# A change to a kernel

A Trainium2 kernel in raw Bass. Each change is traced through the code before it is run; then its result is given, and at the end why.

## The kernel

This version passes the check below. Parts that the changes do not touch are left out, as marked.

~~~python
from contextlib import ExitStack
import concourse.bass as bass
from concourse import mybir
F32 = mybir.dt.float32
I32 = mybir.dt.int32
U8 = mybir.dt.uint8
BF16 = mybir.dt.bfloat16
F16 = mybir.dt.float16
ALU = mybir.AluOpType
ACT = mybir.ActivationFunctionType
AX_X = mybir.AxisListType.X
P = 128
RPP = 4
GROUP = P * RPP
UNIT = 2 * GROUP
CPB = 4
BLOCK = P * CPB
BIG = 1e30
# ... lines 19 to 29 left out
    def at(self, r, n):
        before = len([x for x in self.rounds if x < r]) * self.per_round
        return (n + before) * self.step + (self.step == 1)
def gnn_kernel(nc, io, out):
    N = io["x"].shape[0]
    E = io["src"].shape[0]
    D = io["x"].shape[1]
    EDIM = io["edge_attr_10"].shape[1]
    HEADS, HDIM = io["L2_gnn_att"].shape
    assert D == P and HEADS * HDIM == D
    Stage.every = []
    UNITS = N // UNIT
    TAILP = (N - UNITS * UNIT - GROUP) // RPP
    assert UNITS * UNIT + GROUP + TAILP * RPP == N and 0 < TAILP <= P
    BLOCKS = -(-E // BLOCK)
    BLOCKS += BLOCKS % 2
    PAIRS = BLOCKS // 2
# ... lines 47 to 54 left out
    SAGE, GAT, TR = "sage", "gat", "tr"
# ... lines 56 to 63 left out
    ROUNDS = [
# ... lines 65 to 74 left out
    R_GAT, R_TR, R_OUT = 6, 7, 8
# ... lines 76 to 83 left out
    ln_rounds = sorted(tails["norm_ln"] + tails["relu_ln"] + tails["gat"] + [R_OUT])
    res_rounds = sorted(tails["norm_ln"] + tails["relu_ln"] + tails["gat"])
    with ExitStack() as ctx:
        def sb(name, shape, dt=F32):
            return ctx.enter_context(nc.sbuf_tensor(name, shape, dt))
        def sb2(name, shape, dt=F32):
            return [sb(f"{name}{k}", shape, dt) for k in range(2)]
        def sem(name):
            return ctx.enter_context(nc.semaphore(name))
        def edge_stage(name, rounds, step=1):
            return Stage([sem(f"{name}{k}") for k in range(2)], rounds, PAIRS, step)
        def unit_stage(name, rounds, step=1):
            return Stage([sem(f"{name}{k}") for k in range(2)], rounds, UNITS + 1, step)
# ... lines 97 to 124 left out
        bn_work = sb("bn_work", [P, 8])
# ... lines 126 to 149 left out
        before_f, after_f = sb("before_f", [BLOCKS, 1]), sb("after_f", [BLOCKS, 1])
        carry_col, carry_row = sb("carry_col", [BLOCKS, 1]), sb("carry_row", [1, BLOCKS + 1])
# ... lines 152 to 161 left out
        before_ones, rest_ones = sb("before_ones", [P, P], BF16), sb("rest_ones", [P, P], BF16)
        all_ones, no_ones = sb("all_ones", [P, P], BF16), sb("no_ones", [P, P], BF16)
        place_f = sb("place_f", [P, CPB])
        place_idx, rec_rows = sb2("place_idx", [P, CPB], I32), sb2("rec_rows", [P, CPB, REC])
        g_idx = sb2("g_idx", [P, 2 * CPB], I32)
        s_idx = sb2("s_idx", [P, CPB], I32)
        gath = sb2("gath", [P, CPB, P])
        gath_d = sb2("gath_d", [P, CPB, P])
        run = sb2("run", [P, BLOCK])
        y_rows = sb2("y_rows", [P, CPB, P])
        seg_max, den, num = sb2("seg_max", [P, BLOCK]), sb2("den", [P, BLOCK]), run
        gsrc_t = sb2("gsrc_t", [P, BLOCK])
        attr = sb2("attr", [P, CPB, EDIM])
        attr_t = sb2("attr_t", [EDIM, BLOCK])
        wt_bc = sb2("wt_bc", [P, BLOCK])
        start_neg = sb2("start_neg", [P, BLOCK + 1])
        logit_raw = sb2("logit_raw", [P, BLOCK])
        logit = sb2("logit", [P, BLOCK])
        gdst_t = prod = logit
        full_max = sb2("full_max", [P, BLOCK])
        msg = full_max
        expd = sb2("expd", [P, BLOCK])
        carry = sb2("carry", [P, 4])
        den_inv = sb2("den_inv", [P, 2, CPB * HEADS])
        h_in, agg_in, res_in = sb2("h_in", [P, RPP, P]), sb2("agg_in", [P, RPP, P]), sb2("res_in", [P, RPP, P])
        h_t = sb2("h_t", [P, RPP, P])
        total, t2 = sb2("total", [P, RPP, P]), sb2("t2", [P, RPP, P])
        t1, sq = ([zeros[:, (2 * n + k) * GROUP:(2 * n + k + 1) * GROUP].rearrange("p (j f) -> p j f", j=RPP)
# ... lines 190 to 196 stand in the diff
        ht_bank = [ctx.enter_context(nc.psum_tensor(f"ht_bank{k}", [P, GROUP], F32)) for k in range(2)]
        o_bank = [ctx.enter_context(nc.psum_tensor(f"o_bank{k}", [P, GROUP], F32)) for k in range(2)]
        filled, loaded, prep, prep_pe, prep_act, prep_pool = (sem(n) for n in ("filled", "loaded", "prep", "prep_pe", "prep_act", "prep_pool"))
        zeroed, keep_out, keep_in, padded, tables_done = (sem(n) for n in ("zeroed", "keep_out", "keep_in", "padded", "tables_done"))
        key_ready = sem("key_ready")
        ends_in = sem("ends_in")
# ... lines 203 to 217 left out
        gidx_ready = Stage([sem(f"gidx_ready{q}") for q in range(2)], all_edges, PAIRS + 1)
# ... lines 219 to 247 left out
        ss_ready = unit_stage("ss_ready", norm_rounds)
        nrm_ready = unit_stage("nrm_ready", norm_rounds)
        t1_ready = unit_stage("t1_ready", t1_rounds)
        t2_ready = unit_stage("t2_ready", ln_rounds)
        var_ready = unit_stage("var_ready", ln_rounds)
        sd_ready = unit_stage("sd_ready", ln_rounds)
        gvar_ready = unit_stage("gvar_ready", tails["gat"])
        gsd_ready = unit_stage("gsd_ready", tails["gat"])
        grs_ready = unit_stage("grs_ready", tails["gat"])
        gln_ready = unit_stage("gln_ready", tails["gat"])
        rs_ready = unit_stage("rs_ready", ln_rounds)
        out_ready = unit_stage("out_ready", all_store)
# ... lines 260 to 262 left out
        fetched = sem("fetched")
# ... lines 264 to 273 left out
            def done(self, instruction):
                self.mark(instruction)
                self.wait()
            def end(self):
                assert self.n == self.per
        def unit_rows(t):
            return t[0:UNITS * UNIT].rearrange("(u h p j) f -> u h p (j f)", h=2, p=P, j=RPP)
        def group_dram(t, u, s):
            if isinstance(u, int):
                first = u * UNIT + s * GROUP
                p = width(u, s)
                return t[first:first + p * RPP].rearrange("(p j) f -> p (j f)", j=RPP)
            return unit_rows(t)[bass.ds(u, 1), s].rearrange("o p f -> (o p) f")
        def width(u, s):
            return TAILP if isinstance(u, int) and u == UNITS and s == 1 else P
        def flat(t, p=P):
            return t[0:p].rearrange("p j f -> p (j f)")
        def bc_rows(t, p):
            return t[0:p].unsqueeze(1).to_broadcast([p, RPP, P])
        def order(r):
            return 1 if ROUNDS[r][0] == GAT else 0
        def schedule(eng, r, edge_pair, before_units, unit):
            end = unit_end[order(r)]
            with eng.Fori(0, PAIRS - 1) as i:
                edge_pair(i)
                before_units(i)
                lo = eng.value_load(end[0:1, bass.ds(i, 1)], min_val=0, max_val=UNITS - 3)
                hi = eng.value_load(end[0:1, bass.ds(i + 1, 1)], min_val=0, max_val=UNITS - 3)
                with eng.If(lo < hi):
                    with eng.Fori(lo, hi) as u:
                        unit(u)
            edge_pair(PAIRS - 1)
            before_units(PAIRS)
            lo = eng.value_load(end[0:1, PAIRS - 1:PAIRS], min_val=0, max_val=UNITS - 3)
            with eng.Fori(lo, UNITS - 2) as u:
                unit(u)
# ... lines 310 to 319 stand in the diff
        at_zero = len(big_zero) * P * 16
        while at_zero < N:
            big_zero.append((at_zero, min(P, (N - at_zero) // RPP), RPP))
            at_zero += big_zero[-1][1] * RPP
# ... lines 324 to 330 left out
        def _(sp):
            sp.wait_ge(filled, FILLS)
            dst, src = io["dst"], io["src"]
            def load(to, of):
                sp.dma_start(to, of).then_inc(loaded, 16)
# ... lines 336 to 362 left out
            for t in range(2):
                if t == 1:
                    for n in range(2):
                        for q in range(2):
                            sp.wait_ge(rec_out[q], (n + 1) * PAIRS * CPB * 16)
# ... lines 368 to 382 left out
            for r in range(NR):
                kind, tail, h_of, res_of, _, _, _, _ = ROUNDS[r]
# ... lines 385 to 390 left out
                def edge_pair(i, r=r, kind=kind):
                    if kind == GAT:
# ... lines 393 to 396 left out
                    if kind == TR and not (isinstance(i, int) and i == PAIRS - 1):
# ... lines 398 to 403 left out
                def before_units(i, r=r):
                    for q in range(2):
                        sp.wait_ge(scattered[q], scattered.at(r, i))
                    sp.sem_inc(sp_turn, 1)
                def load_h(u, r=r, h_of=h_of):
                    for s in range(2):
                        sp.wait_ge(htp_ready[s], htp_ready.at(r, u))
                        sp.sem_inc(sp_turn, 1)
                        sp.dma_start(flat(h_in[s], width(u, s)), group_dram(h_of, u, s)).then_inc(h_loaded[s], 16)
                def unit(u, r=r, res_of=res_of):
                    for s in range(2):
                        sp.wait_ge(sum_ready[s], sum_ready.at(r, u))
                        sp.sem_inc(sp_turn, 1)
                        sp.dma_start(flat(agg_in[s], width(u, s)), group_dram(agg[order(r)], u, s)).then_inc(agg_loaded[s], 16)
                    if res_of is not None:
                        for s in range(2):
                            sp.wait_ge(t2_ready[s], t2_ready.at(r, u))
                            sp.sem_inc(sp_turn, 1)
                            sp.dma_start(flat(res_in[s], width(u, s)), group_dram(res_of, u, s)).then_inc(res_loaded[s], 16)
                    if not isinstance(u, int) or u + 2 <= UNITS:
                        load_h(u + 2)
                if kind == TR:
                    load_attr(0)
                load_h(0)
                load_h(1)
                schedule(sp, r, edge_pair, before_units, unit)
            r = R_OUT
# ... lines 431 to 437 stand in the diff
                    sp.dma_start(flat(agg_in[s], width(u, s)), group_dram(node_x, u, s)).then_inc(agg_loaded[s], 16)
                if not isinstance(u, int) or u + 2 <= UNITS:
                    load_h(u + 2, r, node_a)
            load_h(0, r, node_a)
            load_h(1, r, node_a)
            out_units(sp, out_unit)
        @block.gpsimd
        def _(pool):
# ... lines 446 to 457 left out
            for n in range(2):
                with pool.Fori(0, PAIRS) as i:
                    for q in range(2):
                        pool.wait_ge(slot_ready[q], n * PAIRS + i + 2)
# ... lines 462 to 467 left out
            for r in range(NR):
                kind, _, h_of, _, _, _, _, _ = ROUNDS[r]
# ... lines 470 to 472 left out
                def gathers(q, r=r, kind=kind, h_of=h_of):
# ... lines 474 to 476 left out
                    if kind == TR:
# ... lines 478 to 487 left out
                with pool.Fori(0, PAIRS - 1) as i:
                    for step, q in ((gathers, 0), (gathers, 1), (scatters, 0), (scatters, 1)) if kind != SAGE else (
# ... lines 490 to 498 left out
                for q in range(2):
                    pool.wait_ge(sidx_ready[q], sidx_ready.at(r, PAIRS))
                    pool.wait_ge(y_ready[q], y_ready.at(r, PAIRS))
                    scatters(q)
        @block.tensor
        def _(pe):
# ... lines 505 to 514 left out
            def transposed(tables, semaphore):
                for t, bank in tables:
                    for k in range(CPB):
                        last = pe.transpose(bank[:, k * BLOCKS:(k + 1) * BLOCKS], t[:, k * P:(k + 1) * P],
                                            ident[0:BLOCKS, 0:BLOCKS])
                last.then_inc(semaphore, 1)
# ... lines 521 to 524 left out
            for t in range(2):
# ... lines 526 to 531 left out
                for n in range(2):
# ... lines 533 to 540 left out
                    for m in range(2):
                        for first in range(0, width_n, P):
                            last = min(first + P, width_n)
# ... lines 544 to 578 left out
            for r in range(NR):
                kind, tail = ROUNDS[r][0:2]
                def sage_pair(i, r=r):
                    for q in range(2):
                        pe.wait_ge(gathered[q], gathered.at(r, i + 1))
                        pe.wait_ge(run_ready[q], run_ready.at(r, i))
                        for k in range(CPB):
                            last = pe.transpose(pe_bank[q][:, k * P:(k + 1) * P], gath[q][:, k, :], ident[:])
                        last.then_inc(gt_ready[q], 1)
                    for q in range(2):
                        pe.wait_ge(run_ready[q], run_ready.at(r, i + 1))
                        pe.wait_ge(y_ready[q], y_ready.at(r, i))
                        for k in range(CPB):
                            last = pe.matmul(pe_bank[2 + q][:, k * P:(k + 1) * P], run[q][:, k * P:(k + 1) * P],
                                             w_l[r][:], start=True, stop=True, skip_group_check=True)
                        last.then_inc(yp_ready[q], 1)
                def rows_out(i, q, r):
# ... lines 596 to 598 left out
                    for k in range(CPB):
                        last = pe.matmul(pe_bank[2 + q][:, k * HEADS:(k + 1) * HEADS], den[q][:, k * P:(k + 1) * P],
                                         head_pick[:], start=True, stop=True, skip_group_check=True)
                    last.then_inc(yp_ready[q], 1)
                def gat_front(i, r=r):
                    for q in range(2):
                        pe.wait_ge(gathered[q], gathered.at(r, i + 1))
                        pe.wait_ge(y_ready[q], y_ready.at(r, i))
                        for k in range(CPB):
                            last = pe.transpose(pe_bank[q][:, k * P:(k + 1) * P], gath[q][:, k, :], ident[:])
                        last.then_inc(gt_ready[q], 1)
# ... lines 610 to 614 left out
                def tr_front(i, r=r):
                    for q in range(2):
# ... lines 617 to 621 left out
                        for k in range(CPB):
                            last = pe.transpose(pe_bank[2 + q][:, k * P:(k + 1) * P], gath_d[q][:, k, :], ident[:])
                        last.then_inc(gt_ready[q], 1)
                    for q in range(2):
                        pe.wait_ge(extra_in[q], extra_in.at(r, i + 1))
                        pe.wait_ge(gts_ready[q], gts_ready.at(r, i + 1))
                        for k in range(CPB):
                            last = pe.transpose(pe_bank[q][0:EDIM, k * P:(k + 1) * P], attr[q][:, k, :], ident[:])
                        last.then_inc(at_ready[q], 1)
# ... lines 631 to 640 left out
                def tr_pair(i, r=r):
# ... lines 642 to 649 left out
                    if not (isinstance(i, int) and i == PAIRS - 1):
                        tr_front(i + 1)
                def front(u, r=r, tail=tail):
                    for s in range(2):
                        p = width(u, s)
                        pe.wait_ge(h_loaded[s], h_loaded.at(r, u + 1))
                        pe.wait_ge(ht_ready[s], ht_ready.at(r, u))
                        if tail == "tr" and not (isinstance(u, int) and u == 0):
                            pe.wait_ge(bn_ready[s], bn_ready.at(r, u - 1))
                        for j in range(RPP):
                            last = pe.transpose(ht_bank[s][:, j * P:j * P + p], h_in[s][0:p, j, :], ident[0:p, 0:p])
                        last.then_inc(htp_ready[s], 1)
                    for s in range(2):
                        p = width(u, s)
                        pe.wait_ge(ht_ready[s], ht_ready.at(r, u + 1))
                        pe.wait_ge(sum_ready[s], sum_ready.at(r, u))
                        pe.matmul(o_bank[s][0:p, :], ones_parts[:, 0:p], b_parts[:, r, :].unsqueeze(1).to_broadcast([3, RPP, P]),
                                  start=True, stop=False, skip_group_check=True)
                        for j in range(RPP):
                            last = pe.matmul(o_bank[s][0:p, j * P:(j + 1) * P], h_t[s][:, j, 0:p], w_r[r][:],
                                             start=False, stop=j == RPP - 1, skip_group_check=True)
                        last.then_inc(mm_ready[s], 1)
                def unit(u, r=r, tail=tail):
                    if not isinstance(u, int) or u + 1 <= UNITS:
                        front(u + 1)
                    if tail == "tr":
                        for s in range(2):
                            p = width(u, s)
                            pe.wait_ge(out_ready[s], out_ready.at(r, u + 1))
                            if not isinstance(u, int) or u + 1 <= UNITS:
                                pe.wait_ge(ht_ready[s], ht_ready.at(r, u + 2))
                            for j in range(RPP):
                                last = pe.transpose(ht_bank[s][:, j * P:j * P + p], h_out[s][0:p, j, :], ident[0:p, 0:p])
                            last.then_inc(hot_ready[s], 1)
                if kind == GAT:
                    gat_front(0)
                if kind == TR:
                    tr_front(0)
                front(0)
                schedule(pe, r, {SAGE: sage_pair, GAT: gat_pair, TR: tr_pair}[kind], lambda i: None, unit)
            r = R_OUT
            def out_front(u):
                for s in range(2):
                    p = width(u, s)
                    pe.wait_ge(h_loaded[s], h_loaded.at(r, u + 1))
                    pe.wait_ge(ht_ready[s], ht_ready.at(r, u))
                    for j in range(RPP):
                        last = pe.transpose(ht_bank[s][:, j * P:j * P + p], h_in[s][0:p, j, :], ident[0:p, 0:p])
                    last.then_inc(htp_ready[s], 1)
                for s in range(2):
                    p = width(u, s)
                    pe.wait_ge(ht_ready[s], ht_ready.at(r, u + 1))
                    pe.wait_ge(t2_ready[s], t2_ready.at(r, u))
                    for j in range(RPP):
                        last = pe.transpose(o_bank[s][0:p, j * P:(j + 1) * P], h_t[s][:, j, 0:p], ident[:])
# ... lines 705 to 711 stand in the diff
            for t, first, p, j in [(t, *z) for t in range(2) for z in big_zero]:
                act.dma_start(agg[t][first:first + p * j].rearrange("(p j) f -> p (j f)", j=j),
                              zeros[0:p, 0:j * P]).then_inc(zeroed, 16)
            for to, bank, col in ([(w0_t, pe_bank[0], 0), (w_r[R_GAT], pe_bank[0], P), (wq_t, pe_bank[1], 0),
                                                 (wk_t, pe_bank[1], P), (wv_t, pe_bank[2], 0), (w_r[R_TR], pe_bank[2], P)]):
# ... lines 717 to 720 left out
            act.activation(w_att[:], o_bank[0][:, 0:P], ACT.Copy).then_inc(prep_act, 1)
            act.activation(cols[:, C_BATT:C_BATT + 1], o_bank[0][:, P:P + 1], ACT.Copy).then_inc(prep_act, 1)
            act.wait_ge(tables_done, 1)
            for r in range(NR):
                kind, tail, _, _, h_to, _, _, _ = ROUNDS[r]
                act.wait_ge(keep_in, 16 * len([x for x in keep_loads if x <= r]))
                def sage_pair(i, r=r):
                    for q in range(2):
                        act.wait_ge(yp_ready[q], yp_ready.at(r, i + 1))
                        act.wait_ge(scattered[q], scattered.at(r, i))
                        for k in range(CPB):
                            last = act.activation(y_rows[q][:, k, :], pe_bank[2 + q][:, k * P:(k + 1) * P], ACT.Copy,
                                                  scale=inv[:, bass.ds(2 * i + q, 1), k])
                        last.then_inc(y_ready[q], 1)
                def start_marks(i, q, r):
                    act.wait_ge(shift_ready[q], shift_ready.at(r, i))
                    act.activation(start_neg[q][:, 0:BLOCK], keep[:, bass.ds((2 * i + q) * BLOCK, BLOCK)], ACT.Copy,
                                   scale=BIG, bias=-BIG).then_inc(neg_ready[q], 1)
                def exponentials(i, q, r):
                    act.wait_ge(shift_ready[q], shift_ready.at(r, i + 1))
                    act.activation(carry[q][:, 1:2], carry[q][:, 0:1], ACT.Exp)
                    act.activation(expd[q][:], expd[q][:], ACT.Exp).then_inc(exp_ready[q], 1)
                def gat_front(i, r=r):
# ... lines 744 to 749 left out
                    for q in range(2):
                        act.wait_ge(lin_ready[q], lin_ready.at(r, i + 1))
                        act.activation(logit_raw[q][:], pe_bank[q][:], ACT.Identity,
                                       bias=cols[:, C_BATT:C_BATT + 1]).then_inc(raw_ready[q], 1)
                def tr_front(i, r=r):
# ... lines 755 to 763 left out
                    for q in range(2):
                        start_marks(i, q, r)
                    for q in range(2):
                        act.wait_ge(lin_ready[q], lin_ready.at(r, i + 1))
# ... lines 768 to 775 stand in the diff
                    act.wait_ge(out_ready[s], out_ready.at(r, u + 1))
                    act.dma_start(group_dram(h_to, u, s), flat(h_out[s], width(u, s))).then_inc(stored[s], 16)
                def front(u, r=r):
                    for s in range(2):
                        p = width(u, s)
                        act.wait_ge(htp_ready[s], htp_ready.at(r, u + 1))
                        act.wait_ge(mm_ready[s], mm_ready.at(r, u))
# ... lines 783 to 790 stand in the diff
                            act.wait_ge(sum_ready[s], sum_ready.at(r, u + 1))
# ... lines 792 to 801 stand in the diff
                            act.wait_ge(sum_ready[s], sum_ready.at(r, u + 1))
                            act.wait_ge(stored[s], stored.at(r, u))
                            if tail == "tr":
                                act.wait_ge(hot_ready[s], hot_ready.at(r, u))
                            act.activation(h_out[s][0:p], total[s][0:p], ACT.Relu).then_inc(out_ready[s], 1)
                    if tail == "gat":
                        for s in range(2):
# ... lines 809 to 814 stand in the diff
                            act.activation(small[s][0:p, 1, :], small[s][0:p, 0, :], ACT.Sqrt).then_inc(gsd_ready[s], 1)
# ... lines 816 to 821 stand in the diff
                            last.then_inc(gln_ready[s], 1)
                    if tail in ("norm_ln", "relu_ln", "gat"):
                        for s in range(2):
                            roots(u, s, r)
                        for s in range(2):
                            normalised(u, s, r)
                    for s in range(2):
                        store(u, s, r, h_to)
                def roots(u, s, r):
# ... lines 831 to 860 stand in the diff
            act.wait_ge(bn_coef, 1)
            def out_front(u):
                for s in range(2):
                    p = width(u, s)
                    act.wait_ge(htp_ready[s], htp_ready.at(r, u + 1))
# ... lines 866 to 878 stand in the diff
            out_units(act, out_unit)
            for s in range(2):
                act.wait_ge(stored[s], stored.at(r, UNITS + 1))
        @block.vector
        def _(dve):
# ... lines 884 to 890 left out
            def done(instruction):
                instruction.then_inc(prep, 1)
                n[0] += 1
                dve.wait_ge(prep, n[0])
# ... lines 895 to 906 left out
            dve.memset(spark[:], 0.0)
# ... lines 908 to 915 left out
            for part in range(3):
# ... lines 917 to 920 left out
                else:
                    done(dve.scalar_tensor_tensor(b_parts[:], b_wide[:], ident[0:3, part:part + 1], b_parts[:], ALU.mult, ALU.add))
# ... lines 923 to 929 left out
            def build_tables(t):
# ... lines 931 to 940 left out
                dve.scalar_tensor_tensor(scat_f[:], scat_f[:], float(NW), key_f[:], ALU.mult, ALU.add)
# ... lines 942 to 973 left out
            for n_pass in range(2):
# ... lines 975 to 999 left out
                def place_pair(i, final):
                    for q in range(2):
                        b = 2 * i + q
                        for k in range(CPB):
                            dve.wait_ge(hot, (b + loop) * CPB + k + 1)
                            dve.wait_ge(placed, (b + n_pass * BLOCKS) * CPB + k + 1)
                            if k == 0:
                                dve.wait_ge(slot_ready[1 - q], i + q + n_pass * PAIRS + 1)
                            dve.wait_ge(ranked, (b + n_pass * BLOCKS) * CPB + k + 1)
                            dve.tensor_tensor_reduce(picked[:, 0:width_n], onehot[k][:, 0:width_n], pe_bank[2 + k % 2][:, 0:width_n],
                                                     1.0, 0.0, ALU.mult, ALU.add, place_f[:, k:k + 1]).then_inc(placed, 1)
# ... lines 1011 to 1015 left out
                        dve.wait_ge(rec_out[q], (i + n_pass * PAIRS) * CPB * 16)
# ... lines 1017 to 1034 left out
            dve.sem_inc(fetched, 1)
# ... lines 1036 to 1039 left out
            for r in range(NR):
                kind, tail = ROUNDS[r][0:2]
# ... lines 1042 to 1059 left out
                def sage_pair(i, r=r):
                    for q in range(2):
# ... lines 1062 to 1065 left out
                        dve.tensor_tensor_scan(run[q][:], keep_of(i, q), pe_bank[q][:], run[1 - q][:, BLOCK - 1:BLOCK],
                                               ALU.mult, ALU.add).then_inc(run_ready[q], 1)
                        next_scatter(i, q, r)
                def maxima(i, q, r, st, logits):
                    before = 1 - q
                    dve.wait_ge(neg_ready[q], neg_ready.at(r, i + 1))
                    st.wait()
# ... lines 1073 to 1079 left out
                def sums(i, q, r, st, values, bias_col, weighted_by):
                    before = 1 - q
                    dve.wait_ge(exp_ready[q], exp_ready.at(r, i + 1))
                    if weighted_by is not None:
                        dve.wait_ge(extra_in[q], extra_in.at(r, i + 1))
                        st.done(dve.tensor_tensor(expd[q][:], expd[q][:], weighted_by, ALU.mult))
# ... lines 1086 to 1091 left out
                    st.done(dve.scalar_tensor_tensor(msg[q][:], values, bias_col, expd[q][:], ALU.add, ALU.mult))
                    dve.wait_ge(yp_ready[q], yp_ready.at(r, i))
                    dve.tensor_tensor_scan(den[q][:], keep_of(i, q), expd[q][:], carry[q][:, 2:3], ALU.mult, ALU.add)
                    dve.tensor_tensor_scan(num[q][:], keep_of(i, q), msg[q][:], carry[q][:, 3:4], ALU.mult,
                                           ALU.add).then_inc(sums_ready[q], 1)
                def divided_rows(i, q, r, st):
                    dve.wait_ge(yp_ready[q], yp_ready.at(r, i + 1))
                    st.done(dve.tensor_scalar(den_inv[q][:, 0], pe_bank[2 + q][:, 0:CPB * HEADS], 1e-10, None, ALU.max))
                    st.done(dve.reciprocal(den_inv[q][:, 1], den_inv[q][:, 0]))
# ... lines 1101 to 1105 left out
                def gat_pair(i, r=r, base=esteps, per=eper):
                    st = Steps(dve, edge_steps, base, per, i)
                    for q in range(2):
                        next_gather(i, q, r)
                        dve.wait_ge(raw_ready[q], raw_ready.at(r, i + 1))
                        st.done(dve.scalar_tensor_tensor(logit[q][:], logit_raw[q][:], 0.2, logit_raw[q][:], ALU.mult, ALU.max))
                        maxima(i, q, r, st, logit[q][:])
                    for q in range(2):
                        dve.wait_ge(val_ready[q], val_ready.at(r, i + 1))
                        sums(i, q, r, st, pe_bank[2 + q][:], cols[:, C_B0:C_B0 + 1], wt_bc[q][:])
                    for q in range(2):
                        divided_rows(i, q, r, st)
                        next_scatter(i, q, r)
                    st.end()
                def tr_pair(i, r=r, base=esteps, per=eper):
                    st = Steps(dve, edge_steps, base, per, i)
                    for q in range(2):
                        next_gather(i, q, r)
                        dve.wait_ge(raw_ready[q], raw_ready.at(r, i + 1))
                        dve.scalar_tensor_tensor(prod[q][:], pe_bank[2 + q][:], cols[:, C_BQ:C_BQ + 1], logit_raw[q][:],
                                                 ALU.add, ALU.mult).then_inc(prod_ready[q], 1)
                    for q in range(2):
                        dve.wait_ge(score_ready[q], score_ready.at(r, i + 1))
                        maxima(i, q, r, st, pe_bank[q][:])
                    for q in range(2):
                        dve.wait_ge(val_ready[q], val_ready.at(r, i + 1))
                        sums(i, q, r, st, pe_bank[2 + q][:], cols[:, C_BV:C_BV + 1], None)
                    for q in range(2):
                        divided_rows(i, q, r, st)
                        next_scatter(i, q, r)
                    st.end()
                def statistics(st, s, p, of):
                    for j in range(RPP):
                        last = dve.bn_stats(st6[s][0:p, j, :], of[0:p, j, :])
                    st.done(last)
                    dve.sem_inc(dve_turn, 1)
# ... lines 1142 to 1157 stand in the diff
                    for s in range(2):
# ... lines 1159 to 1165 stand in the diff
                            p = width(u, s)
                            dve.wait_ge(sq_ready[s], sq_ready.at(r, u + 1))
                            dve.tensor_reduce(small[s][0:p, 0, :], sq[s][0:p], AX_X, ALU.add).then_inc(ss_ready[s], 1)
                        for s in range(2):
                            p = width(u, s)
                            dve.wait_ge(nrm_ready[s], nrm_ready.at(r, u + 1))
                            st.done(dve.tensor_scalar(small[s][0:p, 2, :], small[s][0:p, 1, :], 1e-12, None, ALU.max))
                            st.done(dve.reciprocal(small[s][0:p, 5, :], small[s][0:p, 2, :]))
                            if tail == "norm":
                                dve.wait_ge(stored[s], stored.at(r, u))
                                for j in range(RPP):
                                    last = dve.tensor_scalar(h_out[s][0:p, j, :], total[s][0:p, j, :], small[s][0:p, 5, j:j + 1],
                                                             0.0, ALU.mult, ALU.max)
                                last.then_inc(out_ready[s], 1)
# ... lines 1180 to 1185 stand in the diff
                                last.then_inc(t2_ready[s], 1)
                    if tail == "relu_ln":
                        for s in range(2):
# ... lines 1189 to 1194 stand in the diff
                        for s in range(2):
                            p = width(u, s)
                            dve.wait_ge(t1_ready[s], t1_ready.at(r, u + 1))
                            statistics(st, s, p, t1[s])
                            dve.tensor_scalar(small[s][0:p, 0, :], mv[s][0:p, :, 1], 1e-9, None, ALU.add).then_inc(gvar_ready[s], 1)
                        for s in range(2):
                            p = width(u, s)
                            dve.wait_ge(gsd_ready[s], gsd_ready.at(r, u + 1))
                            st.done(dve.reciprocal(small[s][0:p, 2, :], small[s][0:p, 1, :]))
                            dve.scalar_tensor_tensor(small2[s][0:p, 0, :], mv[s][0:p, :, 0], -1.0, small[s][0:p, 2, :],
                                                     ALU.mult, ALU.mult).then_inc(grs_ready[s], 1)
                        for s in range(2):
                            p = width(u, s)
                            dve.wait_ge(res_loaded[s], res_loaded.at(r, u + 1))
                            st.mark(dve.tensor_tensor(res_in[s][0:p], res_in[s][0:p], bc_rows(offset_bc, p), ALU.add))
                        for s in range(2):
                            p = width(u, s)
                            dve.wait_ge(gln_ready[s], gln_ready.at(r, u + 1))
                            st.done(dve.tensor_tensor(t2[s][0:p], t2[s][0:p], bc_rows(scale_bc, p), ALU.mult))
                            dve.tensor_tensor(t2[s][0:p], t2[s][0:p], res_in[s][0:p], ALU.add).then_inc(t2_ready[s], 1)
                    if tail in ("norm_ln", "relu_ln", "gat"):
                        for s in range(2):
                            dve.wait_ge(t2_ready[s], t2_ready.at(r, u + 1))
                        layer_norm(st, u, r)
                    if tail == "tr":
                        for s in range(2):
                            p = width(u, s)
                            g = 2 * u + s
                            dve.wait_ge(hot_ready[s], hot_ready.at(r, u + 1))
                            place = bn_stat[:, g, :] if isinstance(u, int) else bn_stat[:, bass.ds(g, 1), :].rearrange("p o c -> p (o c)")
                            dve.bn_stats(place, ht_bank[s][:].rearrange("p (j n) -> p j n", j=RPP)[:, :, 0:p]).then_inc(bn_ready[s], 1)
                    st.end()
                schedule(dve, r, {SAGE: sage_pair, GAT: gat_pair, TR: tr_pair}[kind], lambda i: None, unit)
                esteps += eper * PAIRS
                usteps += uper * (UNITS + 1)
            for s in range(2):
                dve.wait_ge(bn_ready[s], bn_ready.at(R_TR, UNITS + 1))
            done(dve.bn_aggr(bn_work[:, 0:2], bn_stat[:].rearrange("p g c -> p (g c)")))
            done(dve.tensor_scalar(bn_work[:, 2:3], bn_work[:, 1:2], 1e-5, None, ALU.add))
            dve.sem_inc(bn_var, 1)
            dve.wait_ge(prep_act, 10)
            done(dve.reciprocal(bn_work[:, 6:7], bn_work[:, 3:4]))
            done(dve.tensor_tensor(bn_work[:, 4:5], cols[:, C_GAMMA:C_GAMMA + 1], bn_work[:, 6:7], ALU.mult))
            done(dve.tensor_tensor(bn_work[:, 7:8], bn_work[:, 0:1], bn_work[:, 4:5], ALU.mult))
            done(dve.tensor_tensor(bn_work[:, 5:6], cols[:, C_BETA:C_BETA + 1], bn_work[:, 7:8], ALU.subtract))
# ... lines 1240 to 1256 stand in the diff
        "L0_gnn_b2_l", "L0_gnn_W2_r", "L1_gnn_Wl", "L1_gnn_Wr", "L1_gnn_b", "L2_gnn_W0", "L2_gnn_b0", "L2_gnn_W1",
        "L2_gnn_b1", "L2_gnn_att", "L2_gnn_scale", "L2_gnn_offset", "L3_gnn_Wq", "L3_gnn_bq", "L3_gnn_Wk", "L3_gnn_bk",
        "L3_gnn_Wv", "L3_gnn_bv", "L3_gnn_We", "L3_gnn_Wskip", "L3_gnn_bskip", "L3_gnn_gamma", "L3_gnn_beta"]
def kernel(**inputs):
# ... lines 1261 to 1265 left out
    for name in _INS:
        a = _np.ascontiguousarray(inputs[name])
        arrays[f"in_{name}_dram"] = a
        io[name] = nc.dram_tensor(f"in_{name}_dram", a.shape, mybir.dt.from_np(a.dtype), kind="ExternalInput").ap()
    out = nc.dram_tensor("out_0_dram", inputs["x"].shape, F32, kind="ExternalOutput").ap()
# ... lines 1271 to 1273 left out
~~~

## The check

Each version is built for the chip and then run in the instruction-level simulator with its race detector on. The run must end, and the outputs must be finite and agree with the reference within bounds. A version can fail by a data race, a semaphore race, a deadlock, NaN or inf, wrong values, a read of memory that it has not written, or a refusal by the build. The simulator fills memory that was never written with NaN and refuses most reads of bytes that still belong to an earlier tile.

## Change 1, to the kernel above

~~~diff
--- before.py
+++ after.py
@@ -190,7 +190,7 @@
                    for k in range(2)] for n in range(2))
         h_out = sb2("h_out", [P, RPP, P])
         small = sb2("small", [P, 6, RPP])
-        small2 = sb2("small2", [P, 2, RPP])
+        small2 = sb2("small2", [P, 6, RPP])
         spark = sb("spark", [1, 1])
         st6, mv = sb2("st6", [P, RPP, 6]), sb2("mv", [P, RPP, 2])
         pe_bank = [ctx.enter_context(nc.psum_tensor(f"edge_bank{k}", [P, BLOCK], F32)) for k in range(4)]
@@ -310,10 +310,12 @@
             for u in range(UNITS - 2, UNITS + 1):
                 unit(u)
         def out_units(eng, out_unit):
-            with eng.Fori(0, UNITS - 2) as u:
-                out_unit(u)
-            for u in range(UNITS - 2, UNITS + 1):
-                out_unit(u)
+            twos = (UNITS - 2) // 2
+            with eng.Fori(0, twos) as n:
+                out_unit(2 * n, 0)
+                out_unit(2 * n + 1, 1)
+            for u in range(2 * twos, UNITS + 1):
+                out_unit(u, u % 2)
         PREP_W = [("W0", pe_bank[0], 0), ("W1", pe_bank[0], P), ("Wq", pe_bank[1], 0), ("Wk", pe_bank[1], P),
                   ("Wv", pe_bank[2], 0), ("Wskip", pe_bank[2], P)]
         big_zero = [(n * P * 16, P, 16) for n in range(N // (P * 16))]
@@ -431,7 +433,7 @@
             for s in range(2):
                 sp.wait_ge(stored[s], stored.at(r, 0))
                 sp.sem_inc(sp_turn, 1)
-            def out_unit(u):
+            def out_unit(u, turn):
                 for s in range(2):
                     sp.wait_ge(t2_ready[s], t2_ready.at(r, u))
                     sp.sem_inc(sp_turn, 1)
@@ -705,7 +707,7 @@
                     last.then_inc(mm_ready[s], 1)
             pe.wait_ge(bn_coef, 1)
             out_front(0)
-            out_units(pe, lambda u: out_front(u + 1) if not isinstance(u, int) or u < UNITS else None)
+            out_units(pe, lambda u, turn: out_front(u + 1) if not isinstance(u, int) or u < UNITS else None)
         @block.scalar
         def _(act):
             act.wait_ge(filled, FILLS)
@@ -768,8 +770,12 @@
                         act.activation(logit_raw[q][:], pe_bank[q][:], ACT.Identity,
                                        bias=cols[:, C_BK:C_BK + 1]).then_inc(raw_ready[q], 1)
                 def soft_pair(i, r=r, kind=kind):
+                    if kind == GAT:
+                        fetch(ACT.Exp, 2 * i + 1)
                     for q in range(2):
                         exponentials(i, q, r)
+                    if kind == GAT:
+                        fetch(ACT.Sqrt, 2 * i + 2)
                     if not (isinstance(i, int) and i == PAIRS - 1):
                         {GAT: gat_front, TR: tr_front}[kind](i + 1)
                 def store(u, s, r, h_to):
@@ -783,8 +789,6 @@
                         act.activation(h_t[s][:, :, 0:p], ht_bank[s][:].rearrange("p (j n) -> p j n", j=RPP)[:, :, 0:p],
                                        ACT.Copy).then_inc(ht_ready[s], 1)
                 def unit(u, r=r, tail=tail, h_to=h_to):
-                    if not isinstance(u, int) or u + 1 <= UNITS:
-                        front(u + 1)
                     if tail in ("norm", "norm_ln"):
                         for s in range(2):
                             p = width(u, s)
@@ -792,10 +796,6 @@
                             act.activation(sq[s][0:p], total[s][0:p], ACT.Square).then_inc(sq_ready[s], 1)
                             if tail == "norm_ln":
                                 act.activation(t1[s][0:p], total[s][0:p], ACT.Relu).then_inc(t1_ready[s], 1)
-                        for s in range(2):
-                            p = width(u, s)
-                            act.wait_ge(ss_ready[s], ss_ready.at(r, u + 1))
-                            act.activation(small[s][0:p, 1, :], small[s][0:p, 0, :], ACT.Sqrt).then_inc(nrm_ready[s], 1)
                     if tail in ("relu", "tr"):
                         for s in range(2):
                             p = width(u, s)
@@ -809,6 +809,14 @@
                             p = width(u, s)
                             act.wait_ge(sum_ready[s], sum_ready.at(r, u + 1))
                             act.activation(t1[s][0:p], total[s][0:p], ACT.Relu).then_inc(t1_ready[s], 1)
+                    if not isinstance(u, int) or u + 1 <= UNITS:
+                        front(u + 1)
+                    if tail in ("norm", "norm_ln"):
+                        for s in range(2):
+                            p = width(u, s)
+                            act.wait_ge(ss_ready[s], ss_ready.at(r, u + 1))
+                            act.activation(small[s][0:p, 1, :], small[s][0:p, 0, :], ACT.Sqrt).then_inc(nrm_ready[s], 1)
+                    if tail == "gat":
                         for s in range(2):
                             p = width(u, s)
                             act.wait_ge(gvar_ready[s], gvar_ready.at(r, u + 1))
@@ -816,6 +824,7 @@
                         for s in range(2):
                             p = width(u, s)
                             act.wait_ge(grs_ready[s], grs_ready.at(r, u + 1))
+                            act.wait_ge(out_ready[s], out_ready.at(r, u))
                             for j in range(RPP):
                                 last = act.activation(t2[s][0:p, j, :], t1[s][0:p, j, :], ACT.Identity,
                                                       scale=small[s][0:p, 2, j:j + 1], bias=small2[s][0:p, 0, j:j + 1])
@@ -831,30 +840,28 @@
                     p = width(u, s)
                     act.wait_ge(var_ready[s], var_ready.at(r, u + 1))
                     act.activation(small[s][0:p, 4, :], small[s][0:p, 3, :], ACT.Sqrt).then_inc(sd_ready[s], 1)
-                def normalised(u, s, r):
+                def normalised(u, s, r, of=t2, turn=0):
                     p = width(u, s)
                     act.wait_ge(rs_ready[s], rs_ready.at(r, u + 1))
                     act.wait_ge(stored[s], stored.at(r, u))
                     for j in range(RPP):
-                        last = act.activation(h_out[s][0:p, j, :], t2[s][0:p, j, :], ACT.Identity,
-                                              scale=small[s][0:p, 5, j:j + 1], bias=small2[s][0:p, 1, j:j + 1])
+                        last = act.activation(h_out[s][0:p, j, :], of[s][0:p, j, :], ACT.Identity,
+                                              scale=small2[s][0:p, 2 + 2 * turn, j:j + 1],
+                                              bias=small2[s][0:p, 3 + 2 * turn, j:j + 1])
                     last.then_inc(out_ready[s], 1)
                 def fetch(function, before):
                     act.wait_ge(fetched, before + 1)
                     act.activation(spark[:], spark[:], function).then_inc(fetched, 1)
-                def before_units(i, kind=kind):
-                    if kind == GAT:
-                        fetch(ACT.Sqrt, PAIRS if isinstance(i, int) else i + 1)
                 if r == 0:
                     act.wait_ge(zeroed, ZERO_DMAS * 16)
                     fetch(ACT.Sqrt, 0)
                 if kind == TR:
-                    fetch(ACT.Exp, PAIRS + 1)
+                    fetch(ACT.Exp, 2 * PAIRS + 1)
                     tr_front(0)
                 if kind == GAT:
                     gat_front(0)
                 front(0)
-                schedule(act, r, sage_pair if kind == SAGE else soft_pair, before_units, unit)
+                schedule(act, r, sage_pair if kind == SAGE else soft_pair, lambda i: None, unit)
             act.wait_ge(bn_var, 1)
             act.activation(bn_work[:, 3:4], bn_work[:, 2:3], ACT.Sqrt).then_inc(prep_act, 1)
             r = R_OUT
@@ -866,13 +873,13 @@
                     act.wait_ge(mm_ready[s], mm_ready.at(r, u))
                     act.activation(h_t[s][:, :, 0:p], ht_bank[s][:].rearrange("p (j n) -> p j n", j=RPP)[:, :, 0:p],
                                    ACT.Identity, scale=bn_work[:, 4:5], bias=bn_work[:, 5:6]).then_inc(ht_ready[s], 1)
-            def out_unit(u):
+            def out_unit(u, turn):
                 if not isinstance(u, int) or u < UNITS:
                     out_front(u + 1)
                 for s in range(2):
                     roots(u, s, r)
                 for s in range(2):
-                    normalised(u, s, r)
+                    normalised(u, s, r, (t2, total)[turn], turn)
                 for s in range(2):
                     store(u, s, r, out)
             out_front(0)
@@ -1142,16 +1149,17 @@
                     for j in range(RPP):
                         last = dve.bn_aggr(mv[s][0:p, j, :], st6[s][0:p, j, :])
                     st.done(last)
-                def layer_norm(st, u, r):
+                def layer_norm(st, u, r, of=t2, turn=0):
                     for s in range(2):
                         p = width(u, s)
-                        statistics(st, s, p, t2[s])
+                        statistics(st, s, p, of[s])
                         dve.tensor_scalar(small[s][0:p, 3, :], mv[s][0:p, :, 1], LN_EPS, None, ALU.add).then_inc(var_ready[s], 1)
                     for s in range(2):
                         p = width(u, s)
+                        scale = small2[s][0:p, 2 + 2 * turn, :]
                         dve.wait_ge(sd_ready[s], sd_ready.at(r, u + 1))
-                        st.done(dve.reciprocal(small[s][0:p, 5, :], small[s][0:p, 4, :]))
-                        dve.scalar_tensor_tensor(small2[s][0:p, 1, :], mv[s][0:p, :, 0], -1.0, small[s][0:p, 5, :],
+                        st.done(dve.reciprocal(scale, small[s][0:p, 4, :]))
+                        dve.scalar_tensor_tensor(small2[s][0:p, 3 + 2 * turn, :], mv[s][0:p, :, 0], -1.0, scale,
                                                  ALU.mult, ALU.mult).then_inc(rs_ready[s], 1)
                 def unit(u, r=r, tail=tail, base=usteps, per=uper):
                     st = Steps(dve, unit_steps, base, per, u)
@@ -1159,7 +1167,8 @@
                         p = width(u, s)
                         dve.wait_ge(mm_ready[s], mm_ready.at(r, u + 1))
                         dve.wait_ge(agg_loaded[s], agg_loaded.at(r, u + 1))
-                        dve.wait_ge(out_ready[s], out_ready.at(r, u))
+                        if r not in ln_rounds:
+                            dve.wait_ge(out_ready[s], out_ready.at(r, u))
                         dve.tensor_tensor(flat(total[s], p), o_bank[s][0:p, :], flat(agg_in[s], p), ALU.add).then_inc(sum_ready[s], 1)
                     if tail in ("norm", "norm_ln"):
                         for s in range(2):
@@ -1180,6 +1189,7 @@
                             else:
                                 dve.wait_ge(t1_ready[s], t1_ready.at(r, u + 1))
                                 dve.wait_ge(res_loaded[s], res_loaded.at(r, u + 1))
+                                dve.wait_ge(out_ready[s], out_ready.at(r, u))
                                 for j in range(RPP):
                                     last = dve.scalar_tensor_tensor(t2[s][0:p, j, :], t1[s][0:p, j, :], small[s][0:p, 5, j:j + 1],
                                                                     res_in[s][0:p, j, :], ALU.mult, ALU.add)
@@ -1189,6 +1199,7 @@
                             p = width(u, s)
                             dve.wait_ge(res_loaded[s], res_loaded.at(r, u + 1))
                             dve.wait_ge(sum_ready[s], sum_ready.at(r, u + 1))
+                            dve.wait_ge(out_ready[s], out_ready.at(r, u))
                             dve.scalar_tensor_tensor(flat(t2[s], p), flat(total[s], p), 0.0, flat(res_in[s], p), ALU.max,
                                                      ALU.add).then_inc(t2_ready[s], 1)
                     if tail == "gat":
@@ -1240,17 +1251,18 @@
             dve.sem_inc(bn_coef, 1)
             r = R_OUT
             oper = 2 * 3
-            def out_unit(u):
+            def out_unit(u, turn):
                 st = Steps(dve, unit_steps, usteps, oper, u)
+                of = (t2, total)[turn]
                 for s in range(2):
                     p = width(u, s)
                     dve.wait_ge(mm_ready[s], mm_ready.at(r, u + 1))
                     dve.wait_ge(agg_loaded[s], agg_loaded.at(r, u + 1))
-                    dve.wait_ge(out_ready[s], out_ready.at(r, u))
-                    dve.tensor_tensor(flat(t2[s], p), o_bank[s][0:p, :], flat(agg_in[s], p), ALU.add).then_inc(t2_ready[s], 1)
+                    dve.wait_ge(out_ready[s], out_ready.at(r, u - 1))
+                    dve.tensor_tensor(flat(of[s], p), o_bank[s][0:p, :], flat(agg_in[s], p), ALU.add).then_inc(t2_ready[s], 1)
                 for s in range(2):
                     dve.wait_ge(t2_ready[s], t2_ready.at(r, u + 1))
-                layer_norm(st, u, r)
+                layer_norm(st, u, r, of, turn)
                 st.end()
             out_units(dve, out_unit)
 _INS = ["x", "src", "dst", "edge_attr_10", "edge_weight", "L0_gnn_W1_l", "L0_gnn_b1_l", "L0_gnn_W1_r", "L0_gnn_W2_l",
~~~

### Trace

1. Hunks in order.
 - `small2` grows from 2 to 6 rows of RPP.
 - `out_units` runs two units per trip and passes `turn`; the SP and PE callbacks take it.
 - `soft_pair`: in GAT, `fetch(ACT.Exp, 2*i+1)` and `fetch(ACT.Sqrt, 2*i+2)` stand around the exponentials. They touch `spark` and `fetched`.
 - ACT `unit`: `front(u + 1)` moves behind the Square/Relu work; GAT's t2 write gains an `out_ready` wait.
 - `normalised` and `layer_norm` take `of` and `turn`, and use `small2` rows 2 to 5 instead of `small` row 5 and `small2` row 1.
 - `before_units` is dropped on ACT; TR's fetch constant becomes `2 * PAIRS + 1`.
 - DVE `unit`: the `out_ready` wait before `total` is skipped in LN rounds and set before t2.
 - DVE `out_unit`: alternates `t2` and `total`, waiting `out_ready.at(r, u - 1)`.

2. Space and loop shape. `small2` grows by 4*4*4 = 64 bytes in each of two buffers, which is small. With UNITS = 9, twos = 3: dynamic u = 0..5, static 6..9. With UNITS = 10, twos = 4: dynamic 0..7, static 8..10. The static part starts even, so `u % 2` continues the parity. The last dynamic `u + 2` is at most UNITS-1, a full unit, so `width` is right. SP, PE, ACT and DVE all use the new signature.

3. Could the out round overwrite data still being normalised? DVE at u waits `out_ready.at(r, u - 1)`, so units up to u-2 are complete, and u-2 is the last user of the same `of` and the same `small2` rows. At u=0, `Stage.at` with n=-1 asks one less than the round's start; t2 was last used in GAT. At u=1 the wait is `at(r, 0)`, which covers TR's last Relu read of `total`. `small` rows 3 and 4 are shared across turns, but DVE waits `sd_ready` for u-1 before unit u, and the reciprocal read of row 4 is `st.done` before the next `var_ready`. No overlap remains.

4. LN rounds without the early wait: is `total` free? In norm_ln, DVE waited `sq_ready` and `t1_ready` in unit u-1; in relu_ln its own `t2_ready`; in gat `t1_ready`. At a round's first unit, a previous relu tail was read by ACT. DVE waits `mm_ready.at(r, 1)`, which needs ACT's `front(0)` write of h_t, issued after that Relu. The ACT queue is strict FIFO by the Trainium skill's PSUM page, and `ht_ready` is an engine-attached completion increment. That read is therefore behind.

5. t2 and the LN scales. norm_ln and relu_ln wait `out_ready.at(r, u)` before t2. In gat, ACT waits it before t2; DVE then waits `gln_ready.at(r, u + 1)` before multiplying t2 and before `layer_norm` rewrites `small2` rows 2 and 3. norm_ln's `small` row 5 is no longer read by ACT. In gat, `mv` is rewritten without waiting for the previous `rs_ready` instruction; both are DVE, and a `st.done(last)` of a later bn_stats stands between them on a FIFO queue.

6. Does moving `front(u + 1)` cause a cycle? Take tr at u=1. ACT Relu waits `sum_ready.at(r, 2)`, `stored.at(r, 1)` and `hot_ready.at(r, 1)`. The last comes from PE unit 0, which waits `out_ready.at(r, 1)` and `ht_ready.at(r, 2)`, both made in ACT unit 0. Then ACT `front(2)` needs PE's transposes in PE unit 1, which wait `ht_ready.at(r, 2)` and `bn_ready.at(r, 1)`. DVE supplies that from unit 0. For gat u=0, t1 needs front(0)'s matmul and the `agg_in` load, not front(1); front(1) needs h_loaded unit 1, preloaded. At u=UNITS no front is called. There is no cycle.

7. The `fetched` count. DVE gives 1. Round 0's `fetch(ACT.Sqrt, 0)` waits 1 and makes 2. Pair i=0: Exp waits 2, makes 3; Sqrt waits 3, makes 4. Pair 5: Exp waits 12, makes 13; Sqrt makes 14. Pair PAIRS-1 ends at 2*PAIRS+2, and TR waits exactly 2*PAIRS+2. The ACT self-wait also orders the in-place use of `spark`. The counts hold.

8. What values does `spark` carry? `dve.memset(spark[:], 0.0)` gives 0, and `act.activation(spark[:], spark[:], function)` feeds each result into the next. Formerly this was Sqrt many times on 0 and then a single Exp, giving 1. Now it alternates:
 - Sqrt(0)=0, Exp=1
 - Sqrt=1, Exp=2.718
 - Sqrt=1.649, Exp=5.20
 - Sqrt=2.28, Exp=9.78
 - Sqrt=3.13, Exp=22.8
 - Sqrt=4.78, Exp≈118
 - Sqrt≈10.9, Exp≈5.3e4
 - Sqrt≈231, Exp(231) exceeds fp32's 3.4e38, so inf.
The eighth GAT pair writes inf into `spark`. Later values stay inf.

9. Is the eighth pair reached, and does anything reset `spark`? A pair covers 1024 edges, so more than 7168 edges suffice. E is not printed. The printed `max_val=UNITS - 3` asks for at least 3 units, over 3500 nodes, and a graph of that size usually has more edges than that. No printed line resets `spark` between pairs. No printed line reads it into an output, so the outputs themselves would stay finite; the failure is inf on the way.

10. Remaining places. `small2` rows 2 to 5 are written by DVE before `rs_ready`, and ACT waits `rs_ready.at(r, u + 1)` before reading. The new operands are [p, RPP] SBUF slices and [p, 1] scalars, the same forms as before. `fetch` is bound before `schedule` calls `soft_pair`.

11. Weighing. Orderings and counts close; the self-feeding `spark` overflows deterministically at the eighth Exp of the GAT round, before any output is stored in the out round. The forecast is inf on the way. The doubt is the unseen edge count and whether the finite check covers a scratch element.

Verdict before the run: it produces NaN or inf (chance of passing: 17 in 100).

### Result

The version produced NaN or inf.

~~~text
NonfiniteError: dt.float32@spark_set:[[1, 1], [1, 1]]_acted has 1 nonfinite elements, 100%
~~~

## Trying a fix

Step 8 found it: the message's `spark_set:[[1, 1], [1, 1]]_acted` with 1 nonfinite element is the activation in `fetch`, fed its own result. A repair needs a bounded input at every call; a zero scale supplies it for all callers at once.

~~~diff
--- before.py
+++ after.py
@@ -852,5 +852,5 @@
                 def fetch(function, before):
                     act.wait_ge(fetched, before + 1)
-                    act.activation(spark[:], spark[:], function).then_inc(fetched, 1)
+                    act.activation(spark[:], spark[:], function, scale=0.0).then_inc(fetched, 1)
                 if r == 0:
                     act.wait_ge(zeroed, ZERO_DMAS * 16)
~~~

With `scale=0.0` each call computes the function of 0, so Sqrt gives 0 and Exp gives 1, however many pairs run; `spark` starts from the memset and stays finite. Counts, waits and space are unchanged. What remains is a second fault hidden behind the early stop, in the later GAT units, the TR round or the alternating out round, where the traced orderings in steps 3 to 7 appear to hold. A pass is likely. Chance of passing: 88 in 100.

The patched version passed the check.

The run confirms that a bounded input ends the overflow and that the rest of the change passes; the patched version was not run on a chip. The patch cures the fault: from the memset 0, every Sqrt now gives 0 and every Exp 1. It adds no wait and gives up no part of the change. The cure rests on `spark` staying finite, since a zero scale would not clear an inf.

## Why change 1 failed

The deciding rules are fp32 overflow, from the code's dtype and arithmetic, and the check's demand for finite values. The same self-feeding line stood in the passing kernel, where Sqrt acted repeatedly on 0 and only one Exp ran, at the start of TR, giving 1. No printed line passes `spark` to an output, so as far as the printed code shows the inf stays in scratch. Nothing was run on a chip.

The trace in hindsight. The verdict was right, and step 8 decided it. Step 9 rested on a guess, "a graph of that size usually has more edges than that", because E is not printed; eight pairs do need more than 7168 edges, and the result bears out that enough pairs ran. The result also settles step 11's doubt whether the finite check covers a scratch element: it does. The ordering and count claims of steps 3 to 7 fit the pass of the patched version in the simulator, which settles nothing about the chip.

To carry over. When an activation whose output is also its input is repeated or given a new function order, iterate its value over the full trip count or bound its input, even if nothing reads the result, because this check rejects an activation's inf result even in scratch.
